# A change to a kernel

A Trainium2 kernel in raw Bass. Each change is traced through the code before it is run; then its result is given, and at the end why.

## The inputs

From the reference program:

~~~python
kernel_name = 'mk_seq_preln_d1_jaxref_r4_8b9ab8'
~~~

The reference program's inputs, by name, type and shape:

~~~text
L0_attn_x: float32 [2, 1024, 512]
L0_attn_Wq: float32 [512, 64]
L0_attn_Wk: float32 [512, 64]
L0_attn_Wv: float32 [512, 128]
L0_attn_Wo: float32 [128, 512]
L0_attn_Wb: float32 [512, 64]
L0_attn_bb: float32 [64]
L0_attn_Wd: float32 [512, 64]
L0_attn_bd: float32 [64]
L0_ffn_w1: float32 [1408, 512]
L0_ffn_w2: float32 [1408, 512]
L0_ffn_w3: float32 [512, 1408]
~~~

## The kernel

This version passes the check below. Parts that the changes do not touch are left out, as marked.

~~~python
import concourse.bass as bass
from concourse import mybir
from contextlib import ExitStack
class Steps:
    def __init__(self):
        self.n = 0
    def next(self):
        self.n += 1
        return self.n
def build_gated_delta_ternary_ffn(nc, x, Wq, Wk, Wv, Wo, Wb, bb, Wd, bd, w1, w2, w3, out):
    f32, f16, u32 = mybir.dt.float32, mybir.dt.float16, mybir.dt.uint32
    ALU, ACT, AX = mybir.AluOpType, mybir.ActivationFunctionType, mybir.AxisListType
    B, T, D = x.shape
    K, V, H = Wq.shape[1], Wv.shape[1], w1.shape[0]
    P = 128
    C = T // P
    DT, HT = D // P, H // P
    G = C // 2
    NL = 7
    FRONT = C - 2
    LN_EPS, Q_EPS = 1e-5, 1e-8
    WN = HT * D
    QU = 4
    SL = WN // QU
# ... lines 25 to 33 left out
    with ctx:
# ... lines 35 to 38 left out
        def sem(name):
            return ctx.enter_context(nc.semaphore(name))
        x_sb = sb("x_sb", [P, B, C, D])
        XT = DT * 512
        w_nat = sb("w_nat", [P, 3 * WN + XT])
        nat = [w_nat[:, at:at + WN] for at in (0, WN + XT, 2 * WN + XT)]
        w12T, w3T = sb("w12T", [P, 2 * DT, H], f16), sb("w3T", [P, HT, D], f16)
# ... lines 46 to 48 left out
        wo = sb("wo", [P, D])
        bias = sb("bias", [P, 2])
        store = sb("store", [P, C, 6 * P])
        X = sb("X", [P, NL, 2 * P])
        tot = sb("tot", [P, 2, P])
        tmk = sb("tmk", [P, 2, 2 * 2 * P])
        xn = sb("xn", [P, 2, B, D])
# ... lines 56 to 59 left out
        mv, mv2 = sb("mv", [P, C, B, 2]), sb("mv2", [P, C, B, 2])
        rs0, rs1 = sb("rs0", [P, 2 * C, B]), sb("rs1", [P, 2 * C, 2, B])
        rs, rs2 = sb("rs", [P, C, B]), sb("rs2", [P, C, B])
# ... lines 63 to 65 left out
        ones = sb("ones", [P, P])
        mask = sb("mask", [P, NL, P // 2])
        sc = sb("sc", [P, B, P])
        abs_part = sb("abs_part", [P, 3, QU])
        abs_sum = sb("abs_sum", [P, 3])
        thr = sb("thr", [P, 2, 3])
        under12 = sb("under12", [P, 2, D], f16)
        q12 = sb("q12", [P, QS, 2, D], f16)
        spare = xn[:, 0, :, :].rearrange("p b d -> p (b d)").bitcast(f16).rearrange("p (s d) -> p s d", d=D)
        q3, under3 = spare[:, 0:QS, :], spare[:, QS, :]
        GT = sb("GT", [P, P])
        S = sb("S", [P, V])
        oT = sb("oT", [P, B, P])
# ... lines 79 to 97 stand in the diff
        pab = [lev[:, b * 512:(b + 1) * 512] for b in range(B)]
        pco = [oc[:, b * 512:(b + 1) * 512] for b in range(B)]
        gt_at, upd_at = oc[:, 512 + P:512 + 2 * P], lev[:, 0:P]
        x_in = [sem(f"x_in{c}") for c in range(C)]
# ... lines 102 to 108 stand in the diff
        xn0_ready, xn1_ready = sem("xn0_ready"), sem("xn1_ready")
        tile_T = sem("tile_T")
        xnT0_ready, xnT1_ready = sem("xnT0_ready"), sem("xnT1_ready")
        proj_done, v_done, v_stored = sem("proj_done"), sem("v_done"), sem("v_stored")
        z_copied, z_ready, beta_ready, u_ready = (sem("z_copied"), sem("z_ready"), sem("beta_ready"),
                                                  sem("u_ready"))
# ... lines 115 to 120 stand in the diff
        factors_ready, chain_ready, levels_done = sem("factors_ready"), sem("chain_ready"), sem("levels_done")
        scores_ready, gt_ready, o_done = sem("scores_ready"), sem("gt_ready"), sem("o_done")
        state_ready, oT_ready, attn_done = sem("state_ready"), sem("oT_ready"), sem("attn_done")
        stats2_ready, rstd2_ready, xn2_ready = sem("stats2_ready"), sem("rstd2_ready"), sem("xn2_ready")
        xhi_ready, xlo0_ready, xlo1_ready, xT_in = (sem("xhi_ready"), sem("xlo0_ready"), sem("xlo1_ready"),
                                                    sem("xT_in"))
        gate_done, up_done = sem("gate_done"), sem("up_done")
        sig_ready, hid_ready, hi_ready, lo_ready = (sem("sig_ready"), sem("hid_ready"), sem("hi_ready"),
                                                    sem("lo_ready"))
        down_done, y_ready, y_stored = sem("down_done"), sem("y_ready"), sem("y_stored")
        def kept(c, a, b):
            return store[:, c, a * P:b * P]
# ... lines 133 to 147 left out
        for l in range(NL):
            off.append(off[-1] + P // 2 ** (l + 1))
        def tot_of(c, l):
            return tot[:, c % 2, off[l - 1]:off[l]]
        def factors(c, l):
            n = P // 2 ** (l + 1)
# ... lines 154 to 160 stand in the diff
            return bank[b] if c < FRONT else pd
        def z_bank(c):
            return bank[2] if c < FRONT else pd
        def wo_bank(c, b):
            return bank[b] if c < 2 else pab[b]
        UNITS = HT + DT
        PE_AFTER = {"levels": (2, 8), "o": (4, 10), "wo": (5, 11)}
        DVE_AFTER = {"chain0": (0, 6), "chain1": (1, 7), "masks": (2, 8), "state": (4, 10),
                     "norm2": (5, 11), "apply": (6, 12), "xlo": (7, 13)}
        ACT_AFTER = {"gt": (2, 8), "oT": (4, 10), "xhi": (7, 13)}
        POOL_AFTER = {"fetch": (0, 3), "norm2": (6, 12), "xlo": (7, 13)}
# ... lines 172 to 181 stand in the diff
            return x_sb[:, b, c, :]
        def xT_tile(c, b):
            at = 2 * (c % 2) + b
            return xT[:, c // 2, :, :, at * P:(at + 1) * P].rearrange("p s t n -> p (s t) n")
        def tiles(ap):
            return ap.rearrange("p (t n) -> p t n", t=DT)
# ... lines 188 to 193 left out
        def _(sp_):
            def load_x(c):
                for b in range(B):
                    sp_.dma_start(x_sb[:, b, c, :], x_v[:, b, c, :]).then_inc(x_in[c], 16)
            def load_w(n, h):
# ... lines 199 to 202 left out
                else:
                    at = slice(2 * h, 2 * h + 2)
                    sp_.dma_start(nat[2].rearrange("p (t r) -> p t r", t=DT)[:, at, :], w3_v[:, at, :]
                                  ).then_inc(w_in[n][h], 16)
            load_x(0)
            for dst, w in ((wqk[:, :, 0:K], Wq), (wqk[:, :, K:2 * K], Wk), (wbd[:, :, 0:K], Wb),
# ... lines 209 to 230 stand in the diff
                for b in range(B):
                    sp_.wait_ge((xlo0_ready, xlo1_ready)[b], c + 1)
                    sp_.dma_start_transpose(xT_tile(c, b), xs[:, b, :, :].rearrange("p s n -> p (s n)")
                                            ).then_inc(xT_in, 16)
            def turn_w12(j):
                sp_.wait_ge(quantised12, j + 1)
                sp_.dma_start_transpose(w12T[:, :, j * P:(j + 1) * P],
                                        q12[:, j % QS, :, :].rearrange("p a n -> p (a n)")
                                        ).then_inc(w12_in[j % QS], 16)
            def turn_w3(j):
                sp_.wait_ge(quantised3, j + 1)
                sp_.dma_start_transpose(w3T[:, j, :].rearrange("p (t n) -> p t n", t=DT), q3[:, j % QS, :]
                                        ).then_inc(w3_in[j % QS], 16)
            def store_y(g, m):
                sp_.wait_ge(y_ready, 4 * g + m + 1)
                sp_.dma_start(out_v[:, m % 2, 2 * g + m // 2, :],
# ... lines 247 to 256 stand in the diff
                        for j in W12_AT.get(u, ()):
                            turn_w12(j)
                        for j in W3_AT.get(u, ()):
# ... lines 260 to 264 left out
                    if u >= HT:
                        store_y(g, u - HT)
            sp_.wait_ge(y_stored, 16 * 4 * G)
        @block.gpsimd
        def _(pool):
            st = Steps()
# ... lines 271 to 287 stand in the diff
                    link(nc.gpsimd.affine_select(out=m, in_=level(ones[:, 0:P // 2], l),
                                                     compare_op=ALU.is_ge, fill=0.0, base=0,
                                                     pattern=[[-2 * h, n], [0, h]], channel_multiplier=1))
                    nc.gpsimd.affine_select(out=m, in_=m, compare_op=ALU.is_gt, fill=0.0, base=h,
                                            pattern=[[2 * h, n], [0, h]], channel_multiplier=-1)
            def rstd(c, n, mv, rs, scale, after=None):
# ... lines 294 to 297 left out
                link(nc.gpsimd.tensor_tensor(rs1[:, n, 1, :], rs1[:, n, 0, :], ve[:, n, :], ALU.mult))
                link(nc.gpsimd.tensor_scalar(rs1[:, n, 0, :], rs1[:, n, 1, :], -0.5 * scale, 1.5 * scale,
                                             ALU.mult, ALU.add))
                return nc.gpsimd.tensor_tensor(rs[:, c, :], rs1[:, n, 0, :], rs0[:, n, :], ALU.mult)
            def norm(c):
                pool.wait_ge(stats_ready, c + 1)
# ... lines 304 to 314 stand in the diff
                pool.wait_ge(u_ready, c + 1)
                nc.gpsimd.tensor_tensor(s.sp[:, 0, :], s.u_1, s.e_d, ALU.subtract)
                link(nc.gpsimd.tensor_tensor(s.sp[:, 1, :], s.z_pos, s.z_ln, ALU.add))
                link(nc.gpsimd.tensor_tensor(s.sp[:, 1, :], s.sp[:, 1, :], s.sp[:, 0, :], ALU.subtract))
                nc.gpsimd.tensor_tensor(kept(c, 2, 3), s.sp[:, 1, :], s.zkd[:, 0, :], ALU.mult)
                nc.gpsimd.tensor_copy(kept(c, 0, 1), s.zqb[:, 0, :])
                pool.wait_ge(beta_ready, c + 1)
                nc.gpsimd.tensor_tensor(kept(c, 1, 2), s.zqb[:, 0, :], kept(c, 3, 4),
                                        ALU.mult).then_inc(stored, 1)
            def fetch(c):
# ... lines 325 to 327 left out
                for l in range(NL):
# ... lines 329 to 334 left out
                    turn = nc.gpsimd.tensor_copy(m[:, 1, :, 0], t[:, :, 1])
                    if l < NL - 1:
                        pool.wait_ge(pool_steps, st.next())
                turn.then_inc(factors_ready, 1)
            def norm2(c):
                pool.wait_ge(stats2_ready, c + 1)
                rstd(c, C + c, mv2, rs2, XS).then_inc(rstd2_ready, 1)
            def attn(s, c):
                if s == "fetch":
                    fetch(c)
                if s == "norm2":
                    norm2(c)
                if s == "xlo":
                    xlo(c)
            def xlo(c):
# ... lines 350 to 352 left out
                nc.gpsimd.tensor_tensor(xs[:, 0, 1, :], xn2[:, 0, :], xs[:, 0, 0, :],
                                        ALU.subtract).then_inc(xlo0_ready, 1)
            def low(n):
# ... lines 356 to 388 stand in the diff
                for s, k in stages(POOL_AFTER, u):
                    attn(s, 2 + k)
            for g in range(1, G - 1):
                fetch(2 * g + 2)
# ... lines 393 to 399 stand in the diff
                norm2(2 * g + 3)
                if g == TAIL_G:
                    gates(FRONT)
                xlo(2 * g + 3)
                if g == TAIL_G:
                    gates(FRONT + 1)
        @block.scalar
        def _(act):
            st = Steps()
            def link(ins):
                ins.then_inc(act_steps, 1)
                act.wait_ge(act_steps, st.next())
            nc.scalar.preload_act_table_set("natural_log_exp_and_others")
            def evacuate_T(c):
                act.wait_ge(tile_T, 2 * c + 1)
                if c > 1:
# ... lines 416 to 421 stand in the diff
                    act.wait_ge(tile_T, 2 * c - 3)
                nc.scalar.activation(xn[:, c % 2, 0, :], tile(c, 0), ACT.Identity, scale=rs[:, c, 0:1],
# ... lines 424 to 431 stand in the diff
                    nc.scalar.activation(s.zqb[half(b), :, :], z[0:K, :, b, :], ACT.Copy)
                    copied = nc.scalar.activation(s.zkd[half(b), :, :], z[K:2 * K, :, b, :], ACT.Copy)
                copied.then_inc(z_copied, 1)
            def exps(c):
                s = scratch(c)
                act.wait_ge(z_copied, c + 1)
                nc.scalar.activation(s.z_abs, s.zkd[:, 1, :], ACT.Abs, bias=bias[:, 1:2])
                nc.scalar.activation(s.z_pos, s.zkd[:, 1, :], ACT.Relu, bias=bias[:, 1:2])
                link(nc.scalar.activation(s.e_b, s.zqb[:, 1, :], ACT.Exp, scale=-1.0, bias=bias[:, 0:1]))
                link(nc.scalar.activation(s.e_d, s.z_abs, ACT.Exp, scale=-1.0))
                nc.scalar.activation(s.z_ln, s.e_d, ACT.Ln, bias=ones[:, 0:1]).then_inc(z_ready, 1)
            def absum(i):
                n, q = i // QU, i % QU
# ... lines 445 to 451 stand in the diff
                    act.wait_ge(levels_done, c + 1)
                    nc.scalar.activation(GT[:, :], gt_at, ACT.Copy).then_inc(gt_ready, 1)
                if s == "oT":
                    act.wait_ge(o_done, c + 1)
                    if c > 0:
                        act.wait_ge(attn_done, c)
                    nc.scalar.activation(oT[:, :, :], oc[:, :].rearrange("p (b n) -> p b n", b=B)[:, :, 0:P],
                                         ACT.Copy).then_inc(oT_ready, 1)
                if s == "xhi":
                    if c > 0:
                        act.wait_ge(xT_in, 16 * B * c)
# ... lines 463 to 513 stand in the diff
                if s == "turned0":
                    evacuate_T(c)
                if s == "zcopy":
                    zcopy(c)
                if s == "exps":
                    exps(c)
            def group(g):
                for u in range(UNITS):
                    if u < HT:
                        act.wait_ge(gate_done, g * HT + u + 1)
                        if g * HT + u > 1:
                            act.wait_ge(hid_ready, g * HT + u - 1)
                        nc.scalar.activation(sig[:, u % 2, :], bank[2 * u % 3][:, :], ACT.Sigmoid,
                                             scale=1.0 / XS).then_inc(sig_ready, 1)
                    if 1 <= u <= HT:
                        act.wait_ge(hid_ready, g * HT + u)
                        if u == 1 and g > 0:
# ... lines 531 to 536 stand in the diff
                    if g == TAIL_G:
                        for s, k in stages(ACT_TAIL, u):
                            tail(s, FRONT + k)
# ... lines 540 to 542 left out
        def _(dve):
            st = Steps()
            def link(ins):
                ins.then_inc(dve_steps, 1)
                dve.wait_ge(dve_steps, st.next())
            def statistics(c, stats, mv, out_sem):
# ... lines 549 to 551 left out
                link(done)
                carry_wait()
                for b in range(B):
                    done = nc.vector.bn_aggr(mv[:, c, b, :], stats[:, c, b, :])
                done.then_inc(out_sem, 1)
# ... lines 557 to 562 stand in the diff
                    dve.wait_ge(v_done, c - 1)
                nc.vector.tensor_copy(turned(c)[:, :, 1, :], tiles(t_bank(c, 1)[:, :])).then_inc(xnT1_ready, 1)
            def vcopy(c):
                dve.wait_ge(v_done, c + 1)
                nc.vector.tensor_copy(kept(c, 4, 6), pd[:, 0:B * V]).then_inc(v_stored, 1)
            def gates(c):
                s = scratch(c)
                dve.wait_ge(z_ready, c + 1)
# ... lines 571 to 585 stand in the diff
                for n in range(2):
                    low = nc.vector.tensor_scalar(under12[:, n, :], nat[n][:, j * D:(j + 1) * D],
                                                  thr[:, 1, n:n + 1], None, ALU.is_lt)
                link(low)
                if j >= QS:
                    dve.wait_ge(w12_in[j % QS], 16 * (j // QS))
                for n in range(2):
                    high = nc.vector.scalar_tensor_tensor(q12[:, j % QS, n, :], nat[n][:, j * D:(j + 1) * D],
                                                          thr[:, 0, n:n + 1], under12[:, n, :],
                                                          ALU.is_gt, ALU.subtract)
                high.then_inc(quantised12, 1)
            def quantise3(j):
# ... lines 598 to 603 left out
                nc.vector.scalar_tensor_tensor(tiles(q3[:, j % QS, :]), piece, thr[:, 0, 2:3],
                                               tiles(under3), ALU.is_gt,
                                               ALU.subtract).then_inc(quantised3, 1)
# ... lines 607 to 617 left out
            def attn(s, c):
                if s == "chain0":
                    dve.wait_ge(factors_ready, c + 1)
                    dve.wait_ge(stored, c + 1)
# ... lines 622 to 648 left out
                if s == "norm2":
# ... lines 650 to 652 left out
                    done.then_inc(resid_ready, 1)
                    dve.wait_ge(resid_ready, c + 1)
                    statistics(c, stats2, mv2, stats2_ready)
                if s == "apply":
# ... lines 657 to 661 left out
                    for b in range(B):
                        nc.vector.tensor_scalar(xn2[:, b, :], tile(c, b), mv2[:, c, b, 0:1], rs2[:, c, b:b + 1],
                                                ALU.subtract, ALU.mult).then_inc(xn2_ready, 1)
                if s == "xlo":
                    if c > 0:
                        dve.wait_ge(xT_in, 16 * B * c)
                    dve.wait_ge(xhi_ready, B * c + 2)
                    nc.vector.tensor_tensor(xs[:, 1, 1, :], xn2[:, 1, :], xs[:, 1, 0, :],
                                            ALU.subtract).then_inc(xlo1_ready, 1)
# ... lines 671 to 726 stand in the diff
                        dve.wait_ge(up_done, g * HT + u + 1)
                        dve.wait_ge(sig_ready, g * HT + u + 1)
                        if g * HT + u > 1:
                            dve.wait_ge(hi_ready, g * HT + u - 1)
                            dve.wait_ge(lo_ready, g * HT + u - 1)
                        nc.vector.scalar_tensor_tensor(hid32[:, u % 2, :], bank[(2 * u + 1) % 3][:, :],
                                                       HS / XS, sig[:, u % 2, :], ALU.mult,
                                                       ALU.mult).then_inc(hid_ready, 1)
                    if 1 <= u <= HT and g > 0:
                        dve.wait_ge(hi_ready, g * HT + u)
                        nc.vector.tensor_tensor(hid[:, 1, u - 1, :], hid32[:, (u - 1) % 2, :],
                                                hid[:, 0, u - 1, :], ALU.subtract).then_inc(lo_ready, 1)
                    if u >= HT:
                        m = u - HT
                        dve.wait_ge(down_done, g * DT + m + 1)
                        y = tile(2 * g + m // 2, m % 2)
                        nc.vector.scalar_tensor_tensor(y, bank[(2 * HT + m) % 3][:, :], 1.0 / HS, y, ALU.mult,
                                                       ALU.add).then_inc(y_ready, 1)
# ... lines 745 to 750 stand in the diff
                        for s, k in stages(DVE_AFTER, u):
                            attn(s, 2 * g + 2 + k)
                    if g == TAIL_G:
                        for s, k in stages(DVE_TAIL, u):
                            tail(s, FRONT + k)
# ... lines 756 to 758 left out
        def _(pe):
            pe.wait_ge(consts, 1)
            def transposes(c, b):
                pe.wait_ge((xn0_ready, xn1_ready)[b], c + 1)
                if c < FRONT:
                    if c > 0:
                        pe.wait_ge((xnT0_ready, xnT1_ready)[b], c)
                elif b == 0:
                    pe.wait_ge(v_stored, c)
                else:
                    pe.wait_ge(xnT0_ready, c + 1)
                for t in range(DT):
                    done = nc.tensor.transpose(t_bank(c, b)[:, t * P:(t + 1) * P], xn[:, c % 2, b, t * P:(t + 1) * P],
                                               ident[:, :])
                done.then_inc(tile_T, 1)
            def project_z(c):
                pe.wait_ge(xnT0_ready, c + 1)
                pe.wait_ge(xnT1_ready, c + 1)
                if c > 0:
                    pe.wait_ge(z_copied, c)
                for a, w in enumerate((wqk, wbd)):
                    for t in range(DT):
                        done = nc.tensor.matmul(z_bank(c)[:, a * 256:(a + 1) * 256], w[:, t, :],
                                                turned(c)[:, t, :, :], start=t == 0, stop=t == DT - 1)
                done.then_inc(proj_done, 1)
            def project_v(c):
                if c > 0:
                    pe.wait_ge(v_stored, c)
                if c >= FRONT:
                    pe.wait_ge(z_copied, c + 1)
                for b in range(B):
                    for t in range(DT):
# ... lines 791 to 802 stand in the diff
                    if c > 0:
                        pe.wait_ge(state_ready, c)
                        pe.wait_ge(oT_ready, c)
                        if c > 2:
                            pe.wait_ge(resid_ready, c)
                    for l in range(NL):
# ... lines 809 to 814 left out
                    nc.tensor.transpose(gt_at, Gk(c, NL), ident[:, :]).then_inc(levels_done, 1)
                if s == "o":
# ... lines 817 to 826 left out
                    for b in range(B):
                        done = nc.tensor.matmul(upd_at[half(b), :], GT[:, half(b)], kept(c, 4 + b, 5 + b),
                                                start=True, stop=True)
                    done.then_inc(o_done, 1)
                if s == "wo":
                    pe.wait_ge(oT_ready, c + 1)
# ... lines 833 to 842 stand in the diff
            def tail(s, c):
                if s == "turn0":
                    transposes(c, 0)
                if s == "turn1":
                    transposes(c, 1)
                if s == "z":
# ... lines 849 to 882 stand in the diff
                    if n < 2 and g > 0:
                        pe.wait_ge(y_ready, g * DT - 1 + n)
                    return
                if m < 2 * HT:
                    pe.wait_ge(hid_ready if m % 2 else sig_ready, g * HT + m // 2 + 1)
                else:
                    pe.wait_ge(y_ready, g * DT + m - 2 * HT + 1)
            def group(g):
                if g == 0:
                    pe.wait_ge(resid_ready, 2)
                    pe.wait_ge(z_copied, FRONT)
                pe.wait_ge(xT_in, 64 * g + 64)
                for u in range(UNITS):
# ... lines 896 to 908 left out
                    else:
                        m = u - HT
                        bank_free(g, 2 * HT + m)
                        for part in range(2):
                            for j in range(HT):
                                if m == 0:
                                    pe.wait_ge((hi_ready, lo_ready)[part], g * HT + j + 1)
                                    if g == 0 and part == 0:
                                        pe.wait_ge(w3_in[j % QS], 16 * (j // QS + 1))
                                done = nc.tensor.matmul(bank[(2 * HT + m) % 3][:, :],
                                                        hid[:, part, j, m * P:(m + 1) * P], w3T[:, j, :],
                                                        start=part == 0 and j == 0,
                                                        stop=part == 1 and j == HT - 1)
                        done.then_inc(down_done, 1)
# ... lines 923 to 928 stand in the diff
            for g in range(G):
                group(g)
_INS = ['L0_attn_x', 'L0_attn_Wq', 'L0_attn_Wk', 'L0_attn_Wv', 'L0_attn_Wo', 'L0_attn_Wb', 'L0_attn_bb',
# ... lines 932 to 950 left out
~~~

## The check

Each version is built for the chip and then run in the instruction-level simulator with its race detector on. The run must end, and the outputs must be finite and agree with the reference within bounds. A version can fail by a data race, a semaphore race, a deadlock, NaN or inf, wrong values, a read of memory that it has not written, or a refusal by the build. The simulator fills memory that was never written with NaN and refuses most reads of bytes that still belong to an earlier tile.

## Change 1, to the kernel above

~~~diff
--- before.py
+++ after.py
@@ -79,19 +79,25 @@
         hid = w_nat[:, 0:WN].bitcast(f16).rearrange("p (j s n) -> p s j n", s=2, j=HT)
         xT = w_nat[:, WN:WN + G * XT].bitcast(f16).rearrange("p (g s t n) -> p g s t n", g=G, s=2, t=DT)
         gap = w_nat[:, WN:WN + XT]
-        abs_out = gap[:, 0:SL].bitcast(f16).rearrange("p (s n) -> p s n", s=2)
+        abs_out = [gap[:, 0:SL].bitcast(f16).rearrange("p (s n) -> p s n", s=2)[:, k, :] for k in range(2)]
+        abs3_out = [w3T[:, HT - 6 + 3 * k:HT - 3 + 3 * k, :].rearrange("p a n -> p (a n)")[:, 0:SL]
+                    for k in range(2)]
         xnT_tail = gap.rearrange("p (a t b n) -> p a t b n", a=2, t=DT, b=B)
         late = xnT[:, :, :, :, :].rearrange("p a t b n -> p (a t b n)")
         sig = late[:, 0:2 * 512].rearrange("p (s n) -> p s n", s=2)
         hid32 = late[:, 2 * 512:4 * 512].rearrange("p (s n) -> p s n", s=2)
         X_odd = w12T[:, :, H - 4 * P:H].bitcast(f32)
         class Scratch:
-            def __init__(self, flat):
+            def __init__(self, flat, z_ln=None, u_1=None):
                 self.zqb, self.zkd, self.sp = (
                     flat[:, 2 * n * P:2 * (n + 1) * P].rearrange("p (a n) -> p a n", a=2) for n in range(3))
-                self.e_b, self.e_d, self.z_abs, self.z_pos, self.z_ln, self.u_1 = (
-                    flat[:, n * P:(n + 1) * P] for n in range(6, 12))
-        scratch_front = Scratch(w3T[:, HT - 6:HT, :].rearrange("p a n -> p (a n)").bitcast(f32))
+                self.e_b, self.e_d, self.z_abs, self.z_pos = (flat[:, n * P:(n + 1) * P] for n in range(6, 10))
+                self.z_ln = flat[:, 10 * P:11 * P] if z_ln is None else z_ln
+                self.u_1 = flat[:, 11 * P:12 * P] if u_1 is None else u_1
+        w3T_flat = w3T[:, :, :].rearrange("p a n -> p (a n)").bitcast(f32)
+        aside = w12T[:, :, H - 6 * P:H - 4 * P].bitcast(f32)
+        scratch_front = [Scratch(w3T_flat[:, (HT - 6) * D // 2:HT * D // 2]),
+                         Scratch(w3T_flat[:, 0:10 * P], aside[:, 0, :], aside[:, 1, :])]
         scratch_tail = [Scratch(nat[2][:, (2 + 3 * k) * D:(5 + 3 * k) * D]) for k in range(2)]
         bank = [pb(f"ffn{n}") for n in range(3)]
         lev, oc, pd = pb("lev", n=1024), pb("oc", n=1024), pb("pd")
@@ -102,7 +108,7 @@
         w_in = [[sem(f"w{n + 1}_load{h}") for h in range(2)] for n in range(3)]
         weights_in, wv_in, wo_in = sem("weights_in"), sem("wv_in"), sem("wo_in")
         bias_in = sem("bias_in")
-        consts = sem("consts")
+        consts, filled = sem("consts"), sem("filled")
         resid_ready = sem("resid_ready")
         pool_steps, dve_steps, act_steps = sem("pool_steps"), sem("dve_steps"), sem("act_steps")
         stats_ready, rstd_ready = sem("stats_ready"), sem("rstd_ready")
@@ -115,6 +121,7 @@
         stored = sem("stored")
         abs_done, abs_summed, sums_spread, thr_ready = (sem("abs_done"), sem("abs_summed"), sem("sums_spread"),
                                                         sem("thr_ready"))
+        ABS12, ABS3 = slice(0, 2), slice(2, 3)
         quantised12, quantised3 = sem("quantised12"), sem("quantised3")
         w12_in = [sem(f"w12_in{n}") for n in range(QS)]
         w3_in = [sem(f"w3_in{n}") for n in range(QS)]
@@ -154,7 +161,7 @@
             at = 2 * (2 * P - P // 2 ** l * 2)
             return tmk[:, c % 2, at:at + 4 * n]
         def scratch(c):
-            return scratch_front if c < FRONT else scratch_tail[c - FRONT]
+            return scratch_front[c % 2] if c < FRONT else scratch_tail[c - FRONT]
         def turned(c):
             return (xnT if c < FRONT else xnT_tail)[:, c % 2, :, :, :]
         def t_bank(c, b):
@@ -172,10 +179,10 @@
         TAIL_G = 1
         PE_TAIL = {"turn0": (5, 9), "turn1": (6, 10), "z": (7, 11), "v": (8, 12)}
         ACT_TAIL = {"norm0": (4, 5), "turned0": (6, 10), "zcopy": (8, 12), "exps": (11, 12)}
-        DVE_TAIL = {"mean_var": (2, 3), "turned1": (7, 11), "gates": (12, 13),
+        DVE_TAIL = {"mean_var": (2, 3), "norm1": (4, 5), "turned1": (7, 11), "gates": (12, 13),
                     "vcopy": (8, 12)}
-        W12_AT = {u: (u + 4,) for u in range(HT - 4)}
-        W3_AT = {3: (0,), 4: (1,), 5: (2,), 6: (3,), 7: (4, 5), 8: (6, 7), 9: (8, 9), 10: (10,)}
+        W12_AT = {u: (u + 2,) for u in range(HT - 2)}
+        W3_AT = {4: (0,), 5: (1,), 6: (2,), 7: (3,), 8: (4,), 9: (5, 6), 10: (7, 8), 11: (9, 10)}
         def stages(after, u):
             return [(s, k) for s in after for k in range(2) if after[s][k] == u]
         def tile(c, b):
@@ -209,22 +216,22 @@
                            (wbd[:, :, K:2 * K], Wd)):
                 sp_.dma_start(dst, w.rearrange("(t p) k -> p t k", p=P)).then_inc(weights_in, 16)
             load_x(1)
+            load_x(2)
             sp_.dma_start(wv[:, :, :], Wv.rearrange("(t p) k -> p t k", p=P)).then_inc(wv_in, 16)
             for b in range(B):
                 rows = slice(b * K, (b + 1) * K)
                 sp_.dma_start(bias[rows, 0:1], bb.rearrange("(k o) -> k o", o=1)).then_inc(bias_in, 16)
                 sp_.dma_start(bias[rows, 1:2], bd.rearrange("(k o) -> k o", o=1)).then_inc(bias_in, 16)
             load_w(0, 0)
-            load_x(2)
+            load_x(3)
             load_w(0, 1)
+            load_x(4)
             load_w(1, 0)
-            load_x(3)
+            load_x(5)
             load_w(1, 1)
-            load_x(4)
+            sp_.dma_start(wo[:, :], Wo).then_inc(wo_in, 16)
             load_w(2, 0)
-            load_x(5)
             load_w(2, 1)
-            sp_.dma_start(wo[:, :], Wo).then_inc(wo_in, 16)
             load_x(6)
             load_x(7)
             def turn_x(c):
@@ -247,10 +254,8 @@
                               x_sb[:, m % 2, 2 * g + m // 2, :]).then_inc(y_stored, 16)
             turn_x(0)
             turn_w12(0)
+            turn_x(1)
             turn_w12(1)
-            turn_x(1)
-            turn_w12(2)
-            turn_w12(3)
             for g in range(G):
                 for u in range(UNITS):
                     if g == 0:
@@ -271,17 +276,14 @@
             def link(ins):
                 ins.then_inc(pool_steps, 1)
                 pool.wait_ge(pool_steps, st.next())
-            nc.gpsimd.memset(ones[:, :], 1.0)
             nc.gpsimd.memset(rconst[:, 0, :], LN_EPS)
             nc.gpsimd.memset(rconst[:, 1, :], -0.5)
-            nc.gpsimd.memset(tmk[:, :, :], 1.0)
-            nc.gpsimd.memset(sc[:, :, :], 0.0)
-            nc.gpsimd.memset(S[:, :], 0.0)
             link(nc.gpsimd.memset(ident[:, :], 0.0))
             nc.gpsimd.affine_select(out=ident[:, :], in_=ident[:, :], compare_op=ALU.not_equal,
                                     fill=1.0, base=0, pattern=[[-1, P]], channel_multiplier=1
                                     ).then_inc(consts, 1)
             def make_masks(levels):
+                pool.wait_ge(filled, 1)
                 for l in levels:
                     h, n = 2 ** l, P // 2 ** (l + 1)
                     m = level(mask[:, l, :], l)
@@ -304,11 +306,6 @@
                 link(rstd(c, c, mv, rs, 1.0))
                 nc.gpsimd.tensor_scalar(shift[:, c:c + 1], mv[:, c, 0, 0:1], rs[:, c, 0:1], -1.0,
                                         ALU.mult, ALU.mult).then_inc(rstd_ready, 1)
-            def apply(c):
-                if c > 1:
-                    pool.wait_ge(tile_T, 2 * c - 2)
-                nc.gpsimd.tensor_scalar(xn[:, c % 2, 1, :], tile(c, 1), mv[:, c, 1, 0:1], rs[:, c, 1:2],
-                                        ALU.subtract, ALU.mult).then_inc(xn1_ready, 1)
             def gates(c):
                 s = scratch(c)
                 pool.wait_ge(z_ready, c + 1)
@@ -356,33 +353,27 @@
                 pool.wait_ge(hi_ready, n)
                 nc.gpsimd.tensor_tensor(hid[:, 1, n - 1, :], hid32[:, (n - 1) % 2, :], hid[:, 0, n - 1, :],
                                         ALU.subtract).then_inc(lo_ready, 1)
-            make_masks(range(5, NL))
+            make_masks(range(4, NL))
             norm(0)
-            apply(0)
-            make_masks(range(3, 5))
             norm(1)
-            apply(1)
-            make_masks(range(3))
             norm(2)
-            apply(2)
+            make_masks(range(2, 4))
+            norm(3)
             gates(0)
-            norm(3)
-            apply(3)
+            make_masks(range(2))
             fetch(0)
+            norm(4)
             gates(1)
-            norm(4)
-            apply(4)
             fetch(1)
+            norm(5)
             gates(2)
-            norm(5)
-            apply(5)
             gates(3)
+            norm2(0)
             gates(4)
-            norm2(0)
             xlo(0)
-            gates(5)
             norm2(1)
             xlo(1)
+            gates(5)
             for u in range(UNITS):
                 if 1 <= u <= HT:
                     low(u)
@@ -393,7 +384,6 @@
                 if g == TAIL_G:
                     for k in range(2):
                         norm(FRONT + k)
-                        apply(FRONT + k)
                 fetch(2 * g + 3)
                 norm2(2 * g + 2)
                 xlo(2 * g + 2)
@@ -416,6 +406,13 @@
                     act.wait_ge(v_done, c - 1)
                 nc.scalar.activation(turned(c)[:, :, 0, :], tiles(t_bank(c, 0)[:, :]), ACT.Copy
                                      ).then_inc(xnT0_ready, 1)
+                if c < FRONT:
+                    act.wait_ge(tile_T, 2 * c + 2)
+                    nc.scalar.activation(turned(c)[:, :, 1, :], tiles(t_bank(c, 1)[:, :]), ACT.Copy
+                                         ).then_inc(xnT1_ready, 1)
+            def vcopy(c):
+                act.wait_ge(v_done, c + 1)
+                nc.scalar.activation(kept(c, 4, 6), pd[:, 0:B * V], ACT.Copy).then_inc(v_stored, 1)
             def apply(c):
                 act.wait_ge(rstd_ready, c + 1)
                 if c > 1:
@@ -424,8 +421,8 @@
                                      bias=shift[:, c:c + 1]).then_inc(xn0_ready, 1)
             def zcopy(c):
                 s = scratch(c)
-                if 0 < c < FRONT:
-                    act.wait_ge(stored, c)
+                if 1 < c < FRONT:
+                    act.wait_ge(stored, c - 1)
                 act.wait_ge(proj_done, c + 1)
                 z = z_bank(c)[:, :].rearrange("p (a b n) -> p a b n", a=2, b=B)
                 for b in range(B):
@@ -445,7 +442,9 @@
                 act.wait_ge(w_in[n][q // 2], 16)
                 if i > 1:
                     act.wait_ge(abs_done, i - 1)
-                nc.scalar.activation(abs_out[:, i % 2, :], nat[n][:, q * SL:(q + 1) * SL], ACT.Abs,
+                if n == 2:
+                    act.wait_ge(stored, FRONT - 1)
+                nc.scalar.activation((abs3_out if n == 2 else abs_out)[i % 2], nat[n][:, q * SL:(q + 1) * SL], ACT.Abs,
                                      accum_out=abs_part[:, n, q:q + 1]).then_inc(abs_done, 1)
             def attn(s, c):
                 if s == "gt":
@@ -463,51 +462,55 @@
                     for b in range(B):
                         act.wait_ge(xn2_ready, B * c + b + 1)
                         nc.scalar.activation(xs[:, b, 0, :], xn2[:, b, :], ACT.Copy).then_inc(xhi_ready, 1)
-            act.wait_ge(consts, 1)
+            act.wait_ge(filled, 1)
             apply(0)
             act.wait_ge(bias_in, 64)
             link(nc.scalar.activation(bias[:, 0:1], bias[:, 0:1], ACT.Copy, scale=-1.0))
             evacuate_T(0)
             apply(1)
+            zcopy(0)
             evacuate_T(1)
+            apply(2)
+            exps(0)
+            vcopy(0)
             absum(0)
-            apply(2)
-            zcopy(0)
+            zcopy(1)
             evacuate_T(2)
-            exps(0)
+            apply(3)
+            exps(1)
+            vcopy(1)
             absum(1)
+            zcopy(2)
+            evacuate_T(3)
+            exps(2)
+            apply(4)
+            vcopy(2)
             absum(2)
-            apply(3)
-            zcopy(1)
-            evacuate_T(3)
-            exps(1)
+            attn("gt", 0)
             absum(3)
-            absum(4)
-            absum(5)
-            apply(4)
-            zcopy(2)
+            zcopy(3)
             evacuate_T(4)
-            exps(2)
-            attn("gt", 0)
-            absum(6)
-            absum(7)
-            apply(5)
-            zcopy(3)
-            evacuate_T(5)
             attn("oT", 0)
             exps(3)
+            apply(5)
+            vcopy(3)
+            absum(4)
+            attn("gt", 1)
+            absum(5)
+            zcopy(4)
+            evacuate_T(5)
+            exps(4)
+            attn("oT", 1)
+            vcopy(4)
+            absum(6)
+            attn("xhi", 0)
+            absum(7)
+            zcopy(5)
+            exps(5)
+            vcopy(5)
+            attn("xhi", 1)
             absum(8)
             absum(9)
-            attn("gt", 1)
-            zcopy(4)
-            attn("oT", 1)
-            exps(4)
-            absum(10)
-            absum(11)
-            attn("xhi", 0)
-            zcopy(5)
-            exps(5)
-            attn("xhi", 1)
             def tail(s, c):
                 if s == "norm0":
                     apply(c)
@@ -531,6 +534,8 @@
                             act.wait_ge(down_done, g * DT)
                         nc.scalar.activation(hid[:, 0, u - 1, :], hid32[:, (u - 1) % 2, :],
                                              ACT.Copy).then_inc(hi_ready, 1)
+                    if g == 0 and u < QU - 2:
+                        absum(2 * QU + 2 + u)
                     if g < G - 1:
                         for s, k in stages(ACT_AFTER, u):
                             attn(s, 2 * g + 2 + k)
@@ -557,6 +562,12 @@
             def mean_var(c):
                 dve.wait_ge(x_in[c], 32)
                 statistics(c, stats, mv, stats_ready)
+            def apply(c):
+                dve.wait_ge(rstd_ready, c + 1)
+                if c > 1:
+                    dve.wait_ge(tile_T, 2 * c - 2)
+                nc.vector.tensor_scalar(xn[:, c % 2, 1, :], tile(c, 1), mv[:, c, 1, 0:1], rs[:, c, 1:2],
+                                        ALU.subtract, ALU.mult).then_inc(xn1_ready, 1)
             def evacuate_T(c):
                 dve.wait_ge(tile_T, 2 * c + 2)
                 if c > 1:
@@ -571,15 +582,17 @@
                 nc.vector.tensor_scalar(s.u_1, s.e_d, 1.0, -1.0, ALU.add, ALU.add).then_inc(u_ready, 1)
                 link(nc.vector.tensor_scalar(s.e_b, s.e_b, 1.0, None, ALU.add))
                 nc.vector.reciprocal(kept(c, 3, 4), s.e_b).then_inc(beta_ready, 1)
-            def sum_up():
-                dve.wait_ge(abs_done, 3 * QU)
-                nc.vector.tensor_reduce(abs_sum[:, :], abs_part[:, :, :], AX.X, ALU.add).then_inc(abs_summed, 1)
-            def thresholds():
-                dve.wait_ge(sums_spread, 1)
-                link(nc.vector.tensor_scalar(thr[:, 0, :], pd[:, 0:3], 0.5 / (H * D), 0.5 * Q_EPS,
+            def sum_up(which):
+                dve.wait_ge(abs_done, which.stop * QU)
+                nc.vector.tensor_reduce(abs_sum[:, which], abs_part[:, which, :], AX.X,
+                                        ALU.add).then_inc(abs_summed, 1)
+            def thresholds(which):
+                dve.wait_ge(sums_spread, which.stop - 1)
+                link(nc.vector.tensor_scalar(thr[:, 0, which], pd[:, which], 0.5 / (H * D), 0.5 * Q_EPS,
                                              ALU.mult, ALU.add))
-                nc.vector.tensor_scalar(thr[:, 1, :], thr[:, 0, :], -1.0, None, ALU.mult).then_inc(thr_ready, 1)
-                dve.wait_ge(thr_ready, 1)
+                nc.vector.tensor_scalar(thr[:, 1, which], thr[:, 0, which], -1.0, None,
+                                        ALU.mult).then_inc(thr_ready, 1)
+                dve.wait_ge(thr_ready, which.stop - 1)
             def quantise12(j):
                 if j > 0:
                     dve.wait_ge(quantised12, j)
@@ -671,56 +684,54 @@
             def tail(s, c):
                 if s == "mean_var":
                     mean_var(c)
+                if s == "norm1":
+                    apply(c)
                 if s == "turned1":
                     evacuate_T(c)
                 if s == "vcopy":
                     vcopy(c)
                 if s == "gates":
                     gates(c)
+            nc.vector.memset(S[:, :], 0.0)
+            nc.vector.memset(sc[:, :, :], 0.0)
+            nc.vector.memset(tmk[:, :, :], 1.0)
+            nc.vector.memset(ones[:, :], 1.0).then_inc(filled, 1)
             mean_var(0)
             mean_var(1)
-            evacuate_T(0)
-            evacuate_T(1)
+            apply(0)
             mean_var(2)
-            vcopy(0)
-            evacuate_T(2)
+            apply(1)
+            apply(2)
+            mean_var(3)
             gates(0)
-            mean_var(3)
-            vcopy(1)
-            evacuate_T(3)
+            apply(3)
+            mean_var(4)
             gates(1)
-            mean_var(4)
             attn("chain0", 0)
             attn("chain1", 0)
-            vcopy(2)
-            evacuate_T(4)
-            gates(2)
+            apply(4)
             mean_var(5)
             attn("masks", 0)
+            gates(2)
             attn("chain0", 1)
             attn("chain1", 1)
-            vcopy(3)
-            evacuate_T(5)
             attn("state", 0)
+            apply(5)
             gates(3)
+            attn("masks", 1)
             attn("norm2", 0)
-            attn("masks", 1)
-            vcopy(4)
             attn("state", 1)
             gates(4)
-            sum_up()
             attn("apply", 0)
-            thresholds()
+            attn("norm2", 1)
+            sum_up(ABS12)
             attn("xlo", 0)
-            attn("norm2", 1)
+            thresholds(ABS12)
             quantise12(0)
-            vcopy(5)
+            attn("apply", 1)
+            attn("xlo", 1)
+            quantise12(1)
             gates(5)
-            attn("apply", 1)
-            quantise12(1)
-            attn("xlo", 1)
-            quantise12(2)
-            quantise12(3)
             def group(g):
                 for u in range(UNITS):
                     if u < HT:
@@ -745,6 +756,10 @@
                     if g == 0:
                         for j in W12_AT.get(u, ()):
                             quantise12(j)
+                        if u == 2:
+                            sum_up(ABS3)
+                        if u == 3:
+                            thresholds(ABS3)
                         for j in W3_AT.get(u, ()):
                             quantise3(j)
                     if g < G - 1:
@@ -791,12 +806,11 @@
                         done = nc.tensor.matmul(pd[:, b * V:(b + 1) * V], turned(c)[:, t, b, :], wv[:, t, :],
                                                 start=t == 0, stop=t == DT - 1)
                 done.then_inc(v_done, 1)
-            def spread():
-                pe.wait_ge(abs_summed, 1)
-                pe.wait_ge(v_stored, FRONT - 1)
-                nc.tensor.matmul(pd[:, 0:3], ones[:, :], abs_sum[:, :], start=True, stop=True
+            def spread(which):
+                pe.wait_ge(abs_summed, which.stop - 1)
+                pe.wait_ge(v_stored, FRONT)
+                nc.tensor.matmul(pd[:, which], ones[:, :], abs_sum[:, which], start=True, stop=True
                                  ).then_inc(sums_spread, 1)
-                pe.wait_ge(thr_ready, 1)
             def attn(s, c):
                 if s == "levels":
                     pe.wait_ge(chain_ready, c + 1)
@@ -833,10 +847,8 @@
                     if c >= 2:
                         pe.wait_ge(state_ready, c + 1)
                     else:
-                        pe.wait_ge(xnT0_ready, FRONT)
-                        pe.wait_ge(xnT1_ready, FRONT)
-                        if c > 0:
-                            pe.wait_ge(resid_ready, c)
+                        pe.wait_ge(xnT0_ready, FRONT - 1 + c)
+                        pe.wait_ge(xnT1_ready, FRONT - 1 + c)
                     for b in range(B):
                         done = nc.tensor.matmul(wo_bank(c, b)[:, :], oT[:, b, :], wo[:, :], start=True, stop=True)
                     done.then_inc(attn_done, 1)
@@ -849,34 +861,38 @@
                     project_z(c)
                 if s == "v":
                     project_v(c)
-            for b in range(B):
-                transposes(0, b)
+            def turn(c):
+                for b in range(B):
+                    transposes(c, b)
+            turn(0)
             pe.wait_ge(weights_in, 16 * 4)
-            for b in range(B):
-                transposes(1, b)
             project_z(0)
+            turn(1)
             pe.wait_ge(wv_in, 16)
             project_v(0)
-            for c in range(1, FRONT):
-                if c + 1 < FRONT:
-                    for b in range(B):
-                        transposes(c + 1, b)
-                if c == 3:
-                    attn("levels", 0)
-                if c == 4:
-                    attn("levels", 1)
-                    pe.wait_ge(wo_in, 16)
-                    attn("wo", 0)
-                if c == 5:
-                    attn("wo", 1)
-                project_z(c)
-                if c == 3:
-                    attn("o", 0)
-                if c == 4:
-                    attn("o", 1)
-                if c == FRONT - 1:
-                    spread()
-                project_v(c)
+            project_z(1)
+            turn(2)
+            project_v(1)
+            project_z(2)
+            turn(3)
+            project_v(2)
+            attn("levels", 0)
+            project_z(3)
+            turn(4)
+            attn("o", 0)
+            project_v(3)
+            attn("levels", 1)
+            pe.wait_ge(wo_in, 16)
+            attn("wo", 0)
+            project_z(4)
+            pe.wait_ge(resid_ready, 1)
+            turn(5)
+            attn("o", 1)
+            project_v(4)
+            attn("wo", 1)
+            project_z(5)
+            project_v(5)
+            spread(ABS12)
             def bank_free(g, n):
                 m = n - 3
                 if m < 0:
@@ -923,6 +939,8 @@
                     if g < G - 1:
                         for s, k in stages(PE_AFTER, u):
                             attn(s, 2 * g + 2 + k)
+                    if g == 0 and u == 3:
+                        spread(ABS3)
                     if g == TAIL_G:
                         for s, k in stages(PE_TAIL, u):
                             tail(s, FRONT + k)
~~~

### Trace

1. Hunks in order.
- abs_out becomes a list of two slices in `gap`. abs3_out is new, in w3T. Scratch takes optional z_ln/u_1; scratch_front becomes two sets (w3T high, w3T low plus `aside` in w12T).
- New semaphore `filled`; slices ABS12, ABS3; scratch by c % 2.
- Tables DVE_TAIL, W12_AT, W3_AT. SP load order; turn_x/turn_w12 prologue.
- Pool: memsets and apply removed, prologue reordered.
- ACT: evacuates both halves in front, gets vcopy, zcopy waits stored c-1, absum retargeted and reordered, absum 10 and 11 moved into group 0.
- DVE: apply and memsets added, sum_up/thresholds split, prologue reordered, ABS3 at u=2,3.
- PE: spread split, wo waits changed, prologue reordered, `spread(ABS3)` at u=3.

2. Sizes. W3_AT ends at 10, so HT=11. `4 * g + m + 1` and 512-wide banks give DT=4, D=512. The three tail-free groups and FRONT fit C=8, FRONT=6, G=4. WN=5632, XT=2048, SL=1408.

3. Scratch placement. w3T is 2816 fp32 wide. Set 0 is 1280:2816, exactly 12P; set 1 is 0:1280, exactly 10P. They are disjoint. `aside` is w12T blocks 5 and 6, X_odd blocks 7 to 10: disjoint. Slices are [P,128] fp32, legal.

4. Could scratch set 1 be overwritten while gates(5) on Pool reads it? w12T block 5 is turned after quantise12(5) at u=3. At u=2 DVE waits `lo_ready` ≥ 1, from Pool's low(1), which follows gates(5). w3T block 0 comes at u=4, later still. Closed.

5. Reuse of scratch: `if 1 < c < FRONT: act.wait_ge(stored, c - 1)`. c=2 waits stored 1 (gates(0) finished), c=5 waits 4 (gates(3) finished). Same parity, closed. The stored increment also follows beta_ready, so DVE's reads of e_b are covered.

6. abs3_out: 3 blocks are 1536 f16, cut to 1408. Blocks 5..7 and 8..10 lie on scratch set 0, last used by c=4. absum(8) waits stored 5, after gates(4). W3 transposes start after sum_up(ABS3), which waits abs_done 12. Closed.

7. Deadlock in the prologue. ACT zcopy(1) needs project_z(1), which PE issues before turn(2) and which needs z_copied 1. gt(0) needs levels(0), which needs DVE chain(0), after gates(1), with z_ready 2 from exps(1), ahead of gt(0). PE's `resid_ready, 1` before turn(5) needs DVE norm2(0), which needs masks(1) from levels(1) and attn_done 1 from wo(0); both are issued earlier. DVE thresholds(ABS12) needs project_v(5), v_stored 6, which ACT reaches through zcopy(5), exps(5), vcopy(5) without waiting on thresholds. ABS3: absum 10 and 11 at u=0,1 precede sum_up at u=2; PE spreads at u=3. No cycle in the printed lines.

8. pd. spread(ABS12) waits v_stored 6. spread(ABS3) writes the same bank and waits abs_summed 2, which DVE raises after its ABS12 read. Closed.

9. `filled` is incremented by the last DVE memset. ACT and Pool wait on it; DVE uses S, sc and tmk only behind its own `dve_steps` wait, the `link(done)` in statistics of mean_var(0), and PE's use of `ones` follows DVE through abs_summed. Closed.

10. Now the absum order on ACT. Before, absum(0..11) all preceded `attn("xhi", 0)`. Now the order is `absum(6)`, `attn("xhi", 0)`, `absum(7)`. absum(7) has n = 7//4 = 1, so its target is abs_out[1], in gap, f16 elements 1408..2815.

11. Who else writes gap? `xT = w_nat[:, WN:WN + G * XT]`, and group 0 takes 4096 f16, exactly gap. xT_tile(0, 0) has at=0: for s and t it covers s*2048 + t*512 + 0..127, that is 0..127, 512..639, 1024..1151, 1536..1663, 2048..2175, 2560..2687 and on. The ranges from 1536, 2048 and 2560 fall within 1408..2815, so the bytes overlap.

12. Is turn_x(0) ordered after absum(7)? For b=1 SP waits xlo1_ready, raised by DVE's `attn("xlo", 0)`, which follows `sum_up(ABS12)` with `dve.wait_ge(abs_done, 8)`. So b=1 is ordered. For b=0 SP waits only `xlo0_ready` ≥ 1, from Pool's xlo(0).

13. What does Pool's xlo(0) depend on? It reads xn2[:, 0], written by DVE apply(0), ahead of sum_up, and xs[:, 0, 0], written by the first xhi activation, ahead of absum(7). Pool's preceding items are gates(4) and norm2(0), needing only exps(4) from ACT and DVE gates(4) and norm2(0). None is after absum(7). Three lines of xlo are left out; the DVE twin has a guarded xT_in wait and an xhi_ready wait, and neither would cover abs_done.

14. Could SP have another tie? Its earlier items are loads; issuing them gives no order with ACT. absum(7) itself waits only on w_in[1][1] and abs_done 6. The Trainium skill's DMA page gives the completion semaphore as the author's ordering, and its overview calls unsynchronised access to one memory a hazard. Here no semaphore joins absum(7)'s write to the b=0 transpose's write.

15. In time the activation is likely to finish before the DMA lands, so values may survive; the missing order remains on every schedule. The remaining places close as above. absum(8) onward no longer touches gap, so absum(7) alone is exposed.

16. Forecast: no deadlock or build problem appears. The first failure expected is the detector reporting ACT's abs_out[1] write against SP's transpose into xT_tile(0, 0). Doubt rests on the omitted xlo lines.

Verdict before the run: it fails with a data race (chance of passing: 14 in 100).

### Result

The version failed with a data race.

~~~text
RaceCondition: Single-core race (core 0)
WRITE(w_nat) without proper synchronization with prior op WRITE(w_nat) which is Activation instruction #83, but this WRITE is only synchronized with Activation instructions through #81. The current op is SDMA packets on HWDGE queue of SP (qSPDynamicHW) engines 0,1,2,3,4,5,6,7,8,9,10,11,12,13,14,15 (#32 on engine 0).
Prior Instruction I-960 : ACT Activation wait:S[abs_done]>=6 out=[dt.float16@w_nat_set+12672:[[37888, 128], [1, 1408]], dt.float32@abs_part_set+7:[[12, 128], [1, 1]]] in=[dt.float32@w_nat_set+11904:[[18944, 128], [1, 1408]], 0, 1, 0] func=ActivationFunctionType.Abs  update:S[abs_done]++1
Current Instruction I-85 :  SP DmaTransposeAnt wait:S[xlo0_ready]>=1 out=[dt.float16@w_nat_set+11264:[[37888, 128], [512, 8], [1, 128]]] in=[dt.float16@xs_set:[[2048, 128], [1, 1024]]] tile_src_rows=16 tile_src_cols=128  update:S[xT_in]+=16
~~~

## Trying a fix

Steps 10 to 13 found this fault. The prior op, Activation #83 with `wait:S[abs_done]>=6`, is absum(7), writing abs_out[1] at offset 12672. I-85, waiting `xlo0_ready` >= 1, is turn_x(0) for b=0, ordered only through #81. Putting absum(7) before `attn("xhi", 0)` supplies the order.

~~~diff
--- before.py
+++ after.py
@@ -504,6 +504,6 @@
             vcopy(4)
             absum(6)
+            absum(7)
             attn("xhi", 0)
-            absum(7)
             zcopy(5)
             exps(5)
~~~

Both xhi activations now follow absum(7), so xhi_ready, then `xlo0_ready`, likely carries its write to the transpose. absum(7) waits only for w_in[1][1] and abs_done 6, so the swap adds no cycle, count or space. absum(8) onward writes w3T, outside gap. The remaining doubt is a second fault in the reordered prologue or the w3T reuse that this race hid. Chance of passing: 80 in 100.

The patched version deadlocked.

~~~text
DeadlockException: Deadlock detected!
simulate(): machine quiescent with 17 timeline(s) still parked — deadlock:
  core 0 I-1068: parked on SemWait { wait: SyncWait { sync_type: semaphore, id: 162, ant_name: Some("xn2_ready"), wait_mode: sem_ge_imm, wait_value: Some(7), wait_reg: None }, receive_overhead_ns: 8 }
  core 0 I-1070: parked on DeviceAcquire { device: Engine { engine: Activation, component: WAIT_STAGE }, role: OTHER, parts: DeviceParts { mask: 65535, mode: 0 } }
  core 0 I-1072: parked on DeviceAcquire { device: Engine { engine: Activation, component: WAIT_STAGE }, role: OTHER, parts: DeviceParts { mask: 65535, mode: 0 } }
  core 0 I-137: parked on SemWait { wait: SyncWait { sync_type: semaphore, id: 144, ant_name: Some("quantised3"), wait_mode: sem_ge_imm, wait_value: Some(10), wait_reg: None }, receive_overhead_ns: 0 }
[cut]
~~~

### A second try, on top of the first

The run reports no race: the first fault is gone, and a deadlock that it hid shows. I-1068 is ACT's xhi(3), B*c + b + 1 = 7; I-137 is SP's turn_w3(9), wanting `quantised3` >= 10. The message is cut there. Change 1 moved pieces 9 and 10 in W3_AT from u=9 and 10 to u=11. There, DVE first waits `down_done` >= 1 for m=0, and calls quantise3(9) only afterwards. PE's m=0 matmuls wait `w3_in` for every j up to 10, so down_done needs those pieces: a cycle among DVE, SP and PE. apply(3), at u=12, never raises `xn2_ready` to 7. A repair must quantise all 11 pieces by u=10. Pairs at u=7 to 10 do so, keep the later start at u=4 after thresholds(ABS3), and leave W12_AT, which ends at u=8, untouched.

~~~diff
--- before.py
+++ after.py
@@ -183,5 +183,5 @@
                     "vcopy": (8, 12)}
         W12_AT = {u: (u + 2,) for u in range(HT - 2)}
-        W3_AT = {4: (0,), 5: (1,), 6: (2,), 7: (3,), 8: (4,), 9: (5, 6), 10: (7, 8), 11: (9, 10)}
+        W3_AT = {4: (0,), 5: (1,), 6: (2,), 7: (3, 4), 8: (5, 6), 9: (7, 8), 10: (9, 10)}
         def stages(after, u):
             return [(s, k) for s in after for k in range(2) if after[s][k] == u]
~~~

All 11 pieces are quantised and turned before DVE's first down_done wait, so PE's w3_in waits can be met. SP and DVE read the same table and keep one order; pairs per unit stood there before the change. Block 0 still turns at u=4, after the scratch and abs3_out uses. The risk is a hidden third fault in later groups, where DVE now writes xn for the tail. Chance of passing: 83 in 100.

The patched version passed the check.

The pass confirms both edits together: the swap cures the race, and the new W3_AT removes the cycle. The chip did not run it. The swap's order through Pool's `xlo(0)` rested on left-out lines. Three corrections: before the change, u=10 held `10: (10,)`, no pair; nothing makes the turns finish before DVE's `down_done` wait; and a repair need not quantise every piece by u=10, since quantising pieces 9 and 10 at u=11 ahead of that wait would also break this cycle, which was not run. Given up: pieces 4 to 10 run one unit earlier, and `absum(7)` no longer overlaps the xhi chain.

## Why change 1 failed

The first rule, two writes to the same bytes with no semaphore path, comes from the message; the Trainium skill's big-picture page calls unsynchronised concurrent access a real hazard. In the passing kernel every absum stood before xhi(0), which protected these bytes.

The second rule follows from the in-order queue: work that stands in the same queue as a wait, and on which that wait depends through other engines, has to stand ahead of it. Before the change W3_AT ended at u=10, one unit ahead of DVE's first `down_done` wait.

On a chip, a late ACT write would put absolute weights into xT. In the failing version no semaphore excludes that order, though absum(7)'s wait on a weight load cannot cause it: absum(6), ahead of xhi(0), already waits on the same load. How often it would occur is not run.

The trace in hindsight. Steps 10 to 13 decided the race. Step 13 rested on three left-out lines of Pool's xlo and closed them by analogy; the message's reach into ACT settles that doubt. Step 15's "the activation is likely to finish before the DMA lands" was a timing guess, not run, and its "The remaining places close as above" is false.

The second run refutes step 7's "No cycle in the printed lines" and step 16's "no deadlock or build problem appears". Step 1 lists W3_AT and step 2 reads HT=11 from its end, but no step compared u=11 with the first `down_done` wait at u=HT, which stands in the printed DVE lines. The race hid that fault in the first run; the version with both patches has neither.

To carry over. When a scratch-output instruction is moved later in its queue past the instruction that releases a consumer chain, check every tile that chain writes over the scratch bytes separately, since a wait that covers one batch's tile may not cover the other's. When entries of a schedule table are moved later, check that each of them still stands ahead of any wait in the same queue that needs its result, directly or through other engines.
